# A change to a kernel

A Trainium2 kernel in raw Bass. Each change is traced through the code before it is run; then its result is given, and at the end why.

## The inputs

From the reference program:

~~~python
kernel_name = 'mk_gnn_resnorm_d2_gnn_r8_87a663'
~~~

The reference program's inputs, by name, type and shape:

~~~text
x: float32 [12500, 64]
src: int32 [200000]
dst: int32 [200000]
edge_attr_16: float32 [200000, 16]
L0_gnn_Wf1: float32 [128, 64]
L0_gnn_bf1: float32 [64]
L0_gnn_Ws1: float32 [128, 64]
L0_gnn_bs1: float32 [64]
L0_gnn_Wf2: float32 [128, 64]
L0_gnn_bf2: float32 [64]
L0_gnn_Ws2: float32 [128, 64]
L0_gnn_bs2: float32 [64]
L1_gnn_W0: float32 [64, 64]
L1_gnn_We0: float32 [16, 64]
L1_gnn_as0: float32 [1, 1, 64]
L1_gnn_ad0: float32 [1, 1, 64]
L1_gnn_ae0: float32 [1, 1, 64]
L1_gnn_b0: float32 [64]
L1_gnn_g0: float32 [64]
L1_gnn_beta0: float32 [64]
L1_gnn_W1: float32 [64, 64]
L1_gnn_We1: float32 [16, 64]
L1_gnn_as1: float32 [1, 1, 64]
L1_gnn_ad1: float32 [1, 1, 64]
L1_gnn_ae1: float32 [1, 1, 64]
L1_gnn_b1: float32 [64]
L1_gnn_gf: float32 [64]
L1_gnn_betaf: float32 [64]
~~~

## The kernel

This version passes the check below. Parts that the changes do not touch are left out, as marked.

~~~python
from contextlib import ExitStack
import concourse.bass as bass
from concourse import mybir
from concourse.alu_op_type import AluOpType as ALU
F32 = mybir.dt.float32
BF16 = mybir.dt.bfloat16
I32 = mybir.dt.int32
ACT = mybir.ActivationFunctionType
AX = mybir.AxisListType
ds = bass.ds
P = 128
N = 12500
E = 200000
C = 64
# ... lines 15 to 21 left out
GROUP = 4
UNROLL = 4
# ... lines 24 to 26 left out
ITER = GROUP * UNROLL
UNIT = 2 * GROUP
UNITS = STEPS // UNIT
BUNITS = P // UNIT
SETS = 2
CG_UNROLL = 4
CG_ITERS = UNITS // CG_UNROLL
# ... lines 34 to 38 left out
AW = C + 3
TW = C + 1
ACC_ROW, TAB_ROW, SPREAD_ROW, SPAN_ROW = 0, 32, 64, 96
HALF = P // 2
PARTS = 3
SLOT = 8
RING = UNROLL * GROUP * 2 * C
BIG = NB * 2 * C + RING
PREV, KEY, NEXT, SRC, AE = 0, 1, 1 + P, 2 + P, 2 + 2 * P
# ... lines 48 to 50 left out
def wait(eng, sem, value):
    if isinstance(value, int) and value <= 0:
        return
    eng.wait_ge(sem, value)
def flat(ap):
    return ap.rearrange("p o c -> p (o c)")
class Core:
    def __init__(self, nc, ctx):
# ... lines 59 to 61 left out
        self.rows = [ctx.enter_context(nc.semaphore(f"rows{i}")) for i in range(4)]
        self.row_base = [0] * 4
        self.x1_kept = ctx.enter_context(nc.semaphore("x1_kept"))
        def sb(name, shape, dt=F32):
            return ctx.enter_context(nc.sbuf_tensor(name, shape, dt))
# ... lines 67 to 69 left out
        self.wide = sb("wide", [P, NB * C + NB * AW])
        self.node_b = self.wide[:, 0:NB * C].rearrange("p (b c) -> p b c", c=C)
        self.acc = self.wide[:, NB * C:NB * (C + AW)].rearrange("p (b c) -> p b c", c=AW)
        self.src_idx = sb("src_idx", [P, STEPS + HALF], I32)
        self.dst_rel = sb("dst_rel", [P, STEPS])
# ... lines 75 to 78 left out
        self.onehot = sb("onehot", [P, UNROLL, GROUP, P])
        self.onehot_t = sb("onehot_t", [P, 2, GROUP, P])
        self.msg = sb("msg", [P, UNROLL, GROUP, AW])
# ... lines 82 to 85 left out
        self.iota = sb("iota", [P, P])
# ... lines 87 to 98 left out
        self.pairs = [ctx.enter_context(nc.psum_tensor(f"bank{2 * i}{2 * i + 1}", [P, 2, 512], F32)) for i in range(4)]
        self.psum = [self.pairs[i // 2][:, i % 2, :] for i in range(8)]
        self.zero_bf = sb("zero_bf", [1, P], BF16)
# ... lines 102 to 110 left out
    def sem(self, name):
        handle = self.cur[0].enter_context(self.nc.semaphore(name))
        self.cur[1].append(handle)
        return handle
# ... lines 115 to 120 left out
class Chain:
    def __init__(self, eng, sem, base=0):
        self.eng, self.sem, self.base, self.n = eng, sem, base, 0
    def __call__(self, ins):
        self.n += 1
        ins.then_inc(self.sem, 1)
        self.eng.wait_ge(self.sem, self.base + self.n)
def load_nodes(eng, dst, x, sem):
    full = (NB - 1) * P
    eng.dma_start(dst[:, 0:NB - 1, :], x[0:full, :].rearrange("(b p) c -> p b c", p=P)).then_inc(sem, 16)
    eng.dma_start(dst[0:LAST, NB - 1, :], x[full:N, :]).then_inc(sem, 16)
def setup(k, a):
    nc = k.nc
    k.next_stage()
    s_const, s_pad, s_int = k.sem("set_const"), k.sem("set_pad"), k.sem("set_int")
    s_we, s_w, s_x, s_ea = k.sem("set_edge_weights"), k.sem("set_weights"), k.sem("set_x"), [k.sem("set_ea0"), k.sem("set_ea1")]
    s_rows, s_thr, s_cmp, s_cnt = k.sem("set_rows"), k.sem("set_thr"), k.sem("set_cmp"), k.sem("set_cnt")
    s_trow, s_tcol, s_tidx = k.sem("set_trow"), k.sem("set_tcol"), k.sem("set_tidx")
    s_part, s_blank_ea, s_store = k.sem("set_part"), k.sem("set_blank_ea"), [k.sem("set_store0"), k.sem("set_store1")]
    s_g, s_rel, s_tr, s_out = k.setup_rows, k.sem("set_rel"), k.sem("set_tr"), k.sem("set_out")
    s_wt, s_wtc, s_wv, s_wvc = k.sem("set_wt"), k.sem("set_wtc"), k.sem("set_wv"), k.sem("set_wvc")
    s_ch, s_gw, s_src = k.sem("set_chain"), k.sem("set_gw"), k.sem("set_src")
    s_rb, s_kept = k.sem("set_rel_bf"), [k.sem("set_kept0"), k.sem("set_kept1")]
    s_t, s_tc, s_mq, s_q = (k.sem("set_q_" + x) for x in ("turned", "turned_sb", "far", "copied"))
    s_qst = [k.sem(f"set_q_store{i}") for i in range(3)]
    units = table_units()
    xt = k.work[:, 1240:1240 + 2 * OCT * C].rearrange("p (u j e) -> p u j e", u=2, e=P)
    q_stage = [words.rearrange("p (b c) -> p b c", c=2 * C) for words in (
        k.onehot_t[:, :, :, :].rearrange("p u i c -> p (u i c)"), k.onehot[:, 1:3].rearrange("p u i c -> p (u i c)"),
        k.msg[:, :, :, :].rearrange("p u i c -> p (u i c)")[:, 0:OCT * 2 * C])]
# ... lines 151 to 183 left out
    rel_bf = [k.onehot[:, 0, i, 0:P // 2].bitcast(BF16) for i in range(2)]
# ... lines 185 to 192 left out
    with nc.Block() as block:
        @block.gpsimd
        def _(pool):
# ... lines 196 to 201 left out
            nc.gpsimd.iota(tile1, pattern=[[P, CH]], base=1, channel_multiplier=1, allow_small_or_imprecise_dtypes=True).then_inc(s_const, 1)
            nc.gpsimd.iota(iota_s, pattern=[[1, STEPS]], base=0, channel_multiplier=0, allow_small_or_imprecise_dtypes=True).then_inc(s_const, 1)
# ... lines 204 to 206 left out
            nc.gpsimd.iota(k.iota[:, :], pattern=[[1, P]], base=0, channel_multiplier=0, allow_small_or_imprecise_dtypes=True).then_inc(s_const, 1)
            nc.gpsimd.iota(k.iota_col[:, :], pattern=[[0, 1]], base=0, channel_multiplier=1, allow_small_or_imprecise_dtypes=True).then_inc(s_const, 1)
            nc.gpsimd.iota(step_col, pattern=[[P, CH]], base=0, channel_multiplier=1, allow_small_or_imprecise_dtypes=True).then_inc(s_const, 1)
            nc.gpsimd.iota(first, pattern=[[P, CH]], base=-P, channel_multiplier=0, allow_small_or_imprecise_dtypes=True).then_inc(s_const, 1)
            nc.gpsimd.memset(k.ones_row[:, :], 1.0).then_inc(s_const, 1)
            nc.gpsimd.memset(k.ones_sq[:, :], 1.0).then_inc(s_const, 1)
            nc.gpsimd.memset(k.zero_bf[:, :], 0.0).then_inc(s_const, 1)
# ... lines 214 to 267 left out
        def _(act):
            def load(duo):
                to, done = ea[duo % 2], s_ea[duo % 2]
                for c in range(2 * duo, min(2 * duo + 2, CH)):
                    t0 = c * P
                    if c < CH - 1:
                        act.dma_start(to[:, c % 2], a["edge_attr_16"][t0 * P:(t0 + P) * P, :].rearrange("(p e) d -> p e d", e=P)).then_inc(done, 16)
                    else:
                        act.dma_start(to[0:part, c % 2], a["edge_attr_16"][t0 * P:FULL * P, :].rearrange("(p e) d -> p e d", e=P)).then_inc(done, 16)
                        act.dma_start(to[part:part + 1, c % 2, 0:tail, :], a["edge_attr_16"][FULL * P:E, :].rearrange("(p e) d -> p e d", p=1)).then_inc(done, 16)
# ... lines 278 to 287 left out
            for l in range(2):
                for h, m in enumerate("fs"):
                    big = a[f"L0_gnn_W{m}{l + 1}"]
                    for half in (slice(0, C), slice(C, 2 * C)):
                        w(k.wc[half, l, h * C:(h + 1) * C], big[0:C, :])
                        w(k.wc[half, l, (2 + h) * C:(3 + h) * C], big[C:2 * C, :])
                    w(k.bias[:, l, h * C:(h + 1) * C], a[f"L0_gnn_b{m}{l + 1}"].rearrange("(p c) -> p c", p=1).broadcast_to([P, C]))
            for j, v in enumerate(("b0", "g0", "beta0", "b1", "gf", "betaf")):
                w(k.gvec[:, j, :], a["L1_gnn_" + v].rearrange("(p c) -> p c", p=1).broadcast_to([P, C]))
            def keep(u):
                count = units[u][1]
                act.wait_ge(s_t, u + 1)
                wait(act, s_mq, 2 * (u - 1))
                nc.scalar.activation(xt[:, u % 2, 0:count // 2, :], k.psum[u % 2][:, 0:count * C].rearrange("p (j e) -> p j e", e=P),
                                     ACT.Copy).then_inc(s_tc, 1)
# ... lines 303 to 313 left out
            for duo in range(DUOS + 1):
# ... lines 315 to 319 left out
                for b in batches_after(duo):
                    act.wait_ge(s_tr, b + 1)
                    bank = k.psum[b % 2]
                    nc.scalar.activation(k.dst_rel[:, b * P:(b + 1) * P], bank[:, 0:P], ACT.Copy).then_inc(s_out, 1)
# ... lines 324 to 329 left out
        def _(v):
# ... lines 331 to 334 left out
            for l in range(2):
                link(nc.vector.tensor_copy(aeb[:, l, :], att[:, 3 * l + 2:3 * l + 3].broadcast_to([C, P])))
# ... lines 337 to 361 left out
            for row, width in ((TAB_ROW, 2 * C), (SPREAD_ROW, 2 * PARTS)):
                link(nc.vector.tensor_scalar(k.offsets[row:row + 1, :], b_row, float(NB - 1), float(width), ALU.min, ALU.mult))
            by_unit = b_row.rearrange("p (u i) -> p u i", i=UNIT)
            at_unit = k.offsets[ACC_ROW:ACC_ROW + 1, :].rearrange("p (u i) -> p u i", i=UNIT)
            link(nc.vector.tensor_scalar(at_unit[:, :, 1], by_unit[:, :, 0], float(NB - 1), float(AW), ALU.min, ALU.mult))
            link(nc.vector.tensor_scalar(base, by_unit[:, :, 0], float(NB - UNIT), None, ALU.min))
            link(nc.vector.tensor_scalar(at_unit[:, :, 0], base, float(AW), None, ALU.mult))
            link(nc.vector.scalar_tensor_tensor(by_unit, by_unit, float(NB - 1), base.unsqueeze(2).broadcast_to([1, UNITS, UNIT]), ALU.min, ALU.subtract))
# ... lines 370 to 376 left out
            def parts(duo):
                c0, c1 = 2 * duo, min(2 * duo + 2, CH)
                v.wait_ge(s_ea[duo % 2], 16 * (4 * (duo // 2 + 1) // 2))
                for d in range(D):
                    for l in range(2):
                        to = rows[:, c0:c1, AE + l * P:AE + (l + 1) * P]
                        from_ = ea[duo % 2][:, 0:c1 - c0, :, d]
                        wait(v, s_part, duo * TERMS + 2 * d + l - 1)
                        if d == 0:
                            nc.vector.tensor_scalar(to, from_, vb[:, l, d:d + 1], None, ALU.mult).then_inc(s_part, 1)
                        else:
                            nc.vector.scalar_tensor_tensor(to, from_, vb[:, l, d:d + 1], to, ALU.mult, ALU.add).then_inc(s_part, 1)
# ... lines 389 to 410 left out
        def _(pe):
# ... lines 412 to 438 left out
            turn = turn_units(k, pe, units, s_t, s_tc)
            turn(0)
            for u in range(len(units)):
                if u + 1 < len(units):
                    turn(u + 1)
                pe.wait_ge(s_tc, u + 1)
# ... lines 445 to 457 left out
def turn_units(k, pe, units, s_t, s_tc):
    def turn(u):
        first, count = units[u]
        wait(pe, s_tc, u - 1)
        for j in range(count // 2):
            pair = k.node_a[:, first + 2 * j:first + 2 * j + 2, :].rearrange("p b c -> p (b c)")
            last_one = k.nc.tensor.transpose(k.psum[u % 2][:, j * P:(j + 1) * P], pair, k.ident[:, :])
        last_one.then_inc(s_t, 1)
    return turn
def table_products(k, layer, count, banks, xt, column, done):
    for i in range(count):
        j, odd = i // 2, i % 2
        half = slice(odd * C, odd * C + C)
        last_one = k.nc.tensor.matmul(banks[odd][:, j * 2 * C:(j + 1) * 2 * C], xt[half, j, :],
                                      k.wc[half, layer, column:column + 2 * C], start=True, stop=True)
        if i >= count - 2:
            last_one.then_inc(done, 1)
def cg_tables(k, layer):
# ... lines 476 to 478 left out
    s_t, s_tc, s_mq, s_even, s_odd, s_st = (k.sem(n + x) for x in ("turned", "turned_sb", "far", "even", "odd", "store"))
# ... lines 480 to 482 left out
    units = table_units()
# ... lines 484 to 490 left out
    with nc.Block() as block:
        @block.tensor
        def _(pe):
            turn = turn_units(k, pe, units, s_t, s_tc)
            turn(0)
            for u in range(len(units)):
                if u < last:
                    turn(u + 1)
                pe.wait_ge(s_tc, u + 1)
# ... lines 500 to 503 left out
        def _(act):
            def keep(u):
                count = units[u][1]
                act.wait_ge(s_t, u + 1)
                wait(act, s_mq, 2 * (u - 1))
                nc.scalar.activation(xt[:, u % 2, 0:count // 2, :], k.psum[u % 2][:, 0:count * C].rearrange("p (j e) -> p j e", e=P),
                                     ACT.Copy).then_inc(s_tc, 1)
# ... lines 511 to 515 left out
                nc.scalar.activation(*rows_of(u, 0), ACT.Copy).then_inc(s_even, 1)
        @block.vector
        def _(v):
            for u in range(len(units)):
                v.wait_ge(s_mq, 2 * u + 2)
                nc.vector.tensor_copy(*rows_of(u, 1)).then_inc(s_odd, 1)
        @block.sync
        def _(sp):
            k.clear_old(sp)
            stores = 0
            for lo in range(0, len(units), STORE_UNITS):
                hi = min(lo + STORE_UNITS, len(units))
                b0, b1 = units[lo][0], units[hi - 1][0] + units[hi - 1][1]
                sp.wait_ge(s_even, hi)
                sp.wait_ge(s_odd, hi)
# ... lines 531 to 548 stand in the diff
    return last_one
def counts(eng, first, lo, hi):
    return {c: first + c if isinstance(first, int) else eng.snap(first + c) for c in range(lo, hi + 1)}
def rel_slots(words):
    return [words[:, q * UNIT * P:(q + 1) * UNIT * P].bitcast(BF16) for q in range(2)]
def rel_row(k, pair):
    return k.rel_rows.rearrange("(q s) e -> q (s e)", s=2 * UNIT)[ds(pair, 1), :].broadcast_to([P, 2 * UNIT * P])
def rel_unit(slot, unit):
    return slot[:, unit * UNIT * P:(unit + 1) * UNIT * P]
def by_set(t):
    return [t[:, 2 * j:2 * j + 2].rearrange("p u i c -> p (u i) c") for j in range(SETS)]
def pipelined(eng, iterations, emit):
    emit(0, True, False)
    with eng.Fori(1, iterations) as it:
        emit(it, False, False)
    emit(iterations, False, True)
def stages(u, first, last, *lagged):
    for lag, stage in lagged:
        c = u - lag
        if not (first and c < 0) and not (last and c >= 0):
            stage(c)
def cg_edges(k, layer):
    nc = k.nc
    k.next_stage()
    n = f"cge{layer}_"
    (s_zero, s_S, s_T, s_X0, s_X, s_ln, s_softf, s_softs, s_sig, s_msg, s_agg, s_acc, s_idx, s_act) = (
        k.sem(n + x) for x in ("zero", "onehot", "onehot_t", "pre_half", "pre", "ln", "soft_f", "soft_s", "sig", "msg", "agg", "acc", "idx", "act"))
    s_row, row_base = k.rows, list(k.row_base)
# ... lines 577 to 583 stand in the diff
    xt = k.work[:, 0:2 * OCT * C].rearrange("p (u j e) -> p u j e", u=2, e=P)
    ring = k.big[:, NB * 2 * C:NB * 2 * C + RING].rearrange("p (u i c) -> p u i c", u=UNROLL, c=2 * C)
    acc = k.wide[:, NB * C:NB * (C + AW)]
    rel = rel_slots(k.wide[:, 0:CG_UNROLL * GROUP * P])
    at = CG_UNROLL * GROUP * P
    turned = by_set(k.wide[:, at:at + UNROLL * GROUP * P].rearrange("p (u i c) -> p u i c", u=UNROLL, c=P))
    soft = by_set(k.work[:, 0:UNROLL * GROUP * P].rearrange("p (u i c) -> p u i c", u=UNROLL, c=2 * C))
    onehot, msg = by_set(k.onehot), by_set(k.msg)
    pre = [k.pairs[j][:, :, :].rearrange("p u (i c) -> p (u i) c", c=2 * C) for j in range(SETS)]
    agg = [k.pairs[SETS + j][:, :, :].rearrange("p u c -> p (u c)") for j in range(SETS)]
    width = AW if layer == 0 else C
    f_half, s_half = slice(0, C), slice(C, 2 * C)
    def banks(u):
        at = 2 + u % 3 * 2
        return k.psum[at:at + 2]
    with nc.Block() as block:
        @block.sync
        def _(sp):
            k.clear_old(sp)
            def fetch(it):
                for q in range(2):
                    wait(sp, s_T, (it - 1) * CG_UNROLL + 2 * q + 2 if not isinstance(it, int) or it else 0)
# ... lines 606 to 611 left out
        def _(pool):
            def batch(b):
                for s in range(P):
                    group = s // GROUP
                    if s % GROUP == 0:
                        wait(pool, (s_X0, s_X)[group % 2], b * BUNITS + ((group - UNROLL) // 2 + 1))
                        pool.sem_inc(s_turn, 1)
                    if s % HALF == HALF // 2:
                        start = b * P + (HALF if s < HALF else P)
                        other = (HALF if s < HALF else 0)
                        nc.gpsimd.tensor_copy(k.idx_stage[:, other:other + HALF], k.src_idx[:, ds(start, HALF)]).then_inc(s_idx, 1)
# ... lines 623 to 625 left out
                    pool.indirect_dma_start(out=ring[:, group % UNROLL, s % GROUP, :], out_offset=None, in_=k.q_table,
                                            in_offset=bass.IndirectOffsetOnAxis(ap=k.idx_stage[:, s:s + 1], axis=0)).then_inc(s_row[group % UNROLL], 16)
            nc.gpsimd.tensor_copy(k.idx_stage[:, 0:HALF], k.src_idx[:, 0:HALF]).then_inc(s_idx, 1)
            batch(0)
            with pool.Fori(1, NBATCH) as b:
                batch(b)
        @block.vector
        def _(v):
            nc.vector.memset(k.acc, 0.0).then_inc(s_acc, 1)
            if layer == 0:
                nc.vector.memset(k.msg[:, :, :, C + 2:C + 3], 1.0).then_inc(s_zero, 1)
            for u, (first, count) in enumerate(units):
                v.wait_ge(s_mp, 2 * u + 2)
                for odd in range(2):
# ... lines 640 to 645 stand in the diff
                    start, = load_offsets(k, v, ACC_ROW, it * (CG_UNROLL * UNIT) + c * UNIT, 1, (NB - UNIT) * AW)
                    wait(v, s_agg, n[c + 1])
                    wait(v, s_acc, n[c + 1])
                    to = acc[:, ds(start, UNIT * AW)].rearrange("p (i c) -> p i c", c=AW)[:, :, 0:width]
# ... lines 650 to 656 stand in the diff
                    nc.vector.tensor_scalar(turned[c % SETS].rearrange("p i c -> p (i c)"), rel_unit(rel[c // 2], c % 2), k.iota_col[:, :], None, ALU.is_equal).then_inc(s_T, 1)
                def softs(c):
                    j = c % SETS
                    wait(v, s_ln, n[c + 1])
                    nc.vector.scalar_tensor_tensor(soft[j][:, :, f_half], pre[j][:, :, f_half], 0.0, soft[j][:, :, f_half], ALU.min, ALU.subtract).then_inc(s_softf, 1)
                    nc.vector.scalar_tensor_tensor(soft[j][:, :, s_half], pre[j][:, :, s_half], 0.0, soft[j][:, :, s_half], ALU.max, ALU.add).then_inc(s_softs, 1)
                def message(c):
                    j = c % SETS
                    wait(v, s_sig, n[c + 1])
                    wait(v, s_softs, n[c + 1])
                    nc.vector.tensor_tensor(msg[j][:, :, 0:C], soft[j][:, :, f_half], soft[j][:, :, s_half], ALU.mult).then_inc(s_msg, 1)
                for u in range(CG_UNROLL):
                    stages(u, first, last, (3, add), (1, spread), (0, onehot_t), (1, softs), (1, message))
            pipelined(v, CG_ITERS, iteration)
        @block.scalar
        def _(act):
            act.preload_act_table_set("natural_log_exp_and_others")
            for u, (first, count) in enumerate(units):
                act.wait_ge(s_t, u + 1)
                wait(act, s_mp, 2 * (u - 1))
                nc.scalar.activation(xt[:, u % 2, 0:count // 2, :], k.psum[u % 2][:, 0:count * C].rearrange("p (j e) -> p j e", e=P),
                                     ACT.Copy).then_inc(s_tc, 1)
            def iteration(it):
                n = counts(act, it * CG_UNROLL, -1, 4)
                for c in range(CG_UNROLL):
                    j = c % SETS
# ... lines 683 to 690 left out
                    if layer == 0:
                        wait(act, s_agg, n[c - 1])
                        nc.scalar.activation(msg[j][:, :, C:C + 2], k.ae[:, ds(it * (CG_UNROLL * UNIT) + c * UNIT, UNIT), :], ACT.Copy)
# ... lines 694 to 699 left out
        def _(pe):
            def iteration(it, first, last):
                n = counts(pe, it * CG_UNROLL, -2, 4)
                gathered = it * (CG_UNROLL // SETS * 16 * GROUP)
                blocks, slots = {}, {}
                def form(c, half):
                    j, u = c % SETS, 2 * (c % SETS) + half
                    if half == 0:
                        blocks[c] = load_offsets(k, pe, TAB_ROW, it * (CG_UNROLL * UNIT) + c * UNIT, UNIT, (NB - 1) * 2 * C)
                    pe.wait_ge(s_row[u], gathered + (16 * GROUP * (c // SETS + 1) + row_base[u]))
                    if half == 0:
                        wait(pe, s_softs, n[c - 1])
                    nc.tensor.matmul(k.psum[u][:, :], k.ident[:, :], ring[:, u].rearrange("p i c -> p (i c)"), start=True, stop=False)
                    if half == 0:
                        wait(pe, s_T, n[c + 1])
                    for i in range(GROUP):
                        last_one = nc.tensor.matmul(k.psum[u][:, i * P:(i + 1) * P], turned[j][:, half * GROUP + i, :],
                                                    p_tab[:, ds(blocks[c][half * GROUP + i], 2 * C)], start=False, stop=i == GROUP - 1)
                    last_one.then_inc((s_X0, s_X)[half], 1)
                def segment_sum(c, half):
                    j = c % SETS
                    if half == 0:
                        wait(pe, s_acc, n[c])
                        open_span(nc, k, k.pairs[SETS + j])
                        wait(pe, s_msg, n[c + 1])
                        wait(pe, s_S, n[c + 1])
                    slots = load_offsets(k, pe, SPAN_ROW, it * (CG_UNROLL * UNIT) + c * UNIT + half * GROUP, GROUP, (UNIT - 1) * P)
                    for i in range(GROUP):
                        s = half * GROUP + i
                        nc.tensor.matmul(agg[j][:, ds(slots[i], width)], onehot[j][:, s, :],
                                                    msg[j][:, s, 0:width], start=False, stop=False)
                    if half:
                        close_span(nc, k, k.pairs[SETS + j]).then_inc(s_agg, 1)
                for u in range(CG_UNROLL):
                    stages(u, first, last, (0, lambda c: form(c, 0)), (2, lambda c: segment_sum(c, 1)),
                           (0, lambda c: form(c, 1)), (1, lambda c: segment_sum(c, 0)))
            turn = turn_units(k, pe, units, s_t, s_tc)
            turn(0)
            for u in range(len(units)):
                if u + 1 < len(units):
                    turn(u + 1)
                pe.wait_ge(s_tc, u + 1)
                wait(pe, s_p, 2 * (u - 2))
                table_products(k, layer, units[u][1], banks(u), xt[:, u % 2], 0, s_mp)
            pe.wait_ge(s_p, 2 * len(units))
# ... lines 745 to 747 left out
class LayerNorm:
    def __init__(self, k, n, sq):
        self.k, self.sq = k, sq
        self.s_ch, self.s_cent, self.s_sq, self.s_var, self.s_std, self.s_done = (
            k.sem(f"{n}ln_{x}") for x in ("chain", "centred", "squared", "var", "std", "done"))
        self.mean, self.var = k.node_col[:, 0, :], k.node_col[:, 1, :]
    def vector(self, v, prepare):
# ... lines 755 to 758 left out
        def wide(vec, i):
            b0, b1 = CHUNKS[i]
            return vec[:, b0:b1].unsqueeze(2).broadcast_to([P, b1 - b0, C])
# ... lines 762 to 800 left out
def cg_finish(k, layer, x):
# ... lines 802 to 804 left out
    s_blank, s_x, s_sum, s_pos = (k.sem(n + c) for c in ("blank", "x", "sum", "positive"))
# ... lines 806 to 808 left out
    with nc.Block() as block:
        @block.vector
        def _(v):
# ... lines 812 to 814 left out
            if layer == 0:
                for i in range(len(CHUNKS)):
                    add(i)
                nc.vector.tensor_copy(k.loop_sum[:, :, :], k.acc[:, :, C:AW])
# ... lines 819 to 847 left out
def gat_tables(k, layer):
# ... lines 849 to 851 left out
    s_t, s_tc, s_m, s_even, s_odd, s_keep, s_st, s_ch = (
        k.sem(n + x) for x in ("turned", "turned_sb", "m", "even", "odd", "kept", "store", "chain"))
# ... lines 854 to 857 left out
    units = table_units()
# ... lines 859 to 869 left out
    with nc.Block() as block:
        @block.tensor
        def _(pe):
            turn = turn_units(k, pe, units, s_t, s_tc)
            turn(0)
            for u, (first, count) in enumerate(units):
                if u < last:
                    turn(u + 1)
                pe.wait_ge(s_tc, u + 1)
                wait(pe, s_even, u - 2)
                wait(pe, s_odd, u - 2)
                for i in range(count):
                    half = slice(i % 2 * C, i % 2 * C + C)
                    last_one = nc.tensor.matmul(banks(u)[i % 2][:, i // 2 * P:i // 2 * P + C + 2], xt[half, u % 2, i // 2, :],
                                                k.gw[half, layer, :], start=True, stop=True)
# ... lines 885 to 887 left out
        def _(act):
            def keep(u):
                count = units[u][1]
                act.wait_ge(s_t, u + 1)
                wait(act, s_m, 2 * (u - 1))
                nc.scalar.activation(xt[:, u % 2, 0:count // 2, :], k.psum[u % 2][:, 0:count * C].rearrange("p (j e) -> p j e", e=P),
                                     ACT.Copy).then_inc(s_tc, 1)
# ... lines 895 to 927 left out
                b0, b1 = blocks(lo, hi)
                sp.wait_ge(s_even, hi)
                sp.wait_ge(s_odd, hi)
                sp.dma_start(rows[:, b0:b1, :], stage[:, b0:b1, 0:TW]).then_inc(s_st, 16)
            sp.wait_ge(s_st, 16 * len(parts))
            if layer == 0:
                sp.wait_ge(k.x1_kept, 16 * len(CHUNKS))
def gat_edges(k, layer):
    nc = k.nc
    k.next_stage()
    n = f"gat{layer}_e_"
    (s_zero, a_T, a_X, s_sc, s_x3, s_x3c, s_cc, s_cr, s_tu, s_tub, s_dif, s_exp, s_w, s_wt, s_wsw,
     s_fb, s_fv, s_fe, s_done, e_S, e_m, e_w, e_agg, e_acc, s_ch, s_idx) = (
        k.sem(n + x) for x in (
# ... lines 942 to 948 stand in the diff
    s_turn = k.sem(n + "turn")
    s_rel = [k.sem(f"{n}rel{q}") for q in range(2)]
    acc = k.wide[:, NB * C:NB * (C + AW)]
    buf = [k.big[:, i * P * TW:(i + 1) * P * TW].rearrange("p (s c) -> p s c", c=TW) for i in range(2)]
    w = k.work
    x3 = w[:, 0:3 * P].rearrange("p (j s) -> p j s", s=P)
    x3t = w[:, 3 * P:6 * P].rearrange("p (j e) -> p j e", e=P)
    valid, vneg = w[:, 6 * P:7 * P], w[:, 7 * P:8 * P]
    neq = w[:, 8 * P:9 * P + 1]
    pen = w[:, 9 * P + 8:10 * P + 9]
    fwd = w[:, 11 * P:12 * P]
    seg = w[:, 12 * P:13 * P]
    far = w[:, 13 * P:14 * P]
    wx = w[:, 14 * P:16 * P].rearrange("p (j e) -> p j e", e=P)
    cols = w[:, 18 * P:18 * P + 4]
    carry = w[:, 18 * P + 4:18 * P + 6]
    fac = w[:, 18 * P + 6:18 * P + 7]
    single = w[:, 18 * P + 7:18 * P + 8]
    fpair = w[0:1, 18 * P + 8:18 * P + 10]
    at = 2 * P * TW
    t_row = k.big[0:1, at:at + P + 1]
    u_row = k.big[0:1, at + 136:at + 136 + P + 1]
    crow = k.big[0:1, at + 272:at + 272 + 4 * P]
    at += 272 + 4 * P
    rel = rel_slots(k.big[:, at:at + 2 * UNIT * P])
# ... lines 974 to 979 stand in the diff
    wsw = [words.rearrange("p (s j) -> p s j", j=2) for words in (w[:, 16 * P:18 * P], k.big[:, at:at + 2 * P])]
    near = k.pairs[0][:, :, :].rearrange("p u c -> p (u c)")
    bank_ad = near.rearrange("p (s j) -> p s j", j=SLOT)
    near_sb = k.onehot_t[:, 1, 0:2, :].rearrange("p i c -> p (i c)").rearrange("p (s j) -> p s j", j=2)
    LINKS = 28
    spread_bf = k.spread_bf[:, :, :].rearrange("p b j -> p (b j)")
    BIT = BUNITS // GAT_UNROLL
    OUTER = (NBATCH - 1) // 2
    def over_batches(eng, batch):
        batch(-1, 1, -1)
        batch(0, 0, 0)
        with eng.Fori(0, OUTER - 1) as j:
            batch(j * 2 + 1, 1, j)
            batch(j * 2 + 2, 0, j + 1)
# ... lines 994 to 1003 left out
    with nc.Block() as block:
# ... lines 1005 to 1016 left out
        def _(pool):
            def batch(b, p, turn):
                for s in range(P):
                    half = s // HALF
                    if s % UNIT == 0:
                        if isinstance(b, int) and b < 2:
                            wait(pool, a_X, b * BUNITS + s // UNIT - 1)
                        else:
                            wait(pool, e_m, (b - 2) * BUNITS + (s // UNIT + 1))
                        pool.sem_inc(s_turn, 1)
                    if s == HALF // 2:
# ... lines 1028 to 1030 left out
                        nc.gpsimd.tensor_copy(k.idx_stage[:, HALF:P], k.src_idx[:, ds(b * P + HALF, HALF)]).then_inc(s_idx, 1)
                    if s == HALF + HALF // 2:
                        pool.wait_ge(s_gat[p][0], turn * (16 * HALF) + (16 * HALF + gat_base[p][0]))
                        pool.sem_inc(s_turn, 1)
                        nc.gpsimd.tensor_copy(k.idx_stage[:, 0:HALF], k.src_idx[:, ds(b * P + P, HALF)]).then_inc(s_idx, 1)
                    if s % HALF == 0:
                        pool.wait_ge(s_idx, b * 2 + half + 1)
                        pool.sem_inc(s_turn, 1)
                    pool.indirect_dma_start(out=buf[p][:, s, :], out_offset=None, in_=k.xl_table,
                                            in_offset=bass.IndirectOffsetOnAxis(ap=k.idx_stage[:, s:s + 1], axis=0)).then_inc(s_gat[p][half], 16)
            nc.gpsimd.tensor_copy(k.idx_stage[:, 0:HALF], k.src_idx[:, 0:HALF]).then_inc(s_idx, 1)
            batch(0, 0, 0)
            batch(1, 1, 0)
            with pool.Fori(1, OUTER) as j:
                batch(j * 2, 0, j)
                batch(j * 2 + 1, 1, j)
            batch(NBATCH - 1, 0, OUTER)
        @block.vector
        def _(v):
            nc.vector.memset(k.acc, 0.0).then_inc(e_acc, 1)
# ... lines 1051 to 1056 stand in the diff
                nc.vector.tensor_scalar(turned[c].rearrange("p i c -> p (i c)"), rel_unit(rel[slot], c), k.iota_col[:, :], None, ALU.is_equal).then_inc(a_T, 1)
            def turn_first(pair):
                for slot in range(2):
                    n = counts(v, pair * 2 * GAT_UNROLL + slot * GAT_UNROLL, -1, 0)
                    for c in range(GAT_UNROLL):
                        turn_onehot(c, slot, pair, n)
            turn_first(0)
            with v.Fori(1, BIT // 2) as pair:
                turn_first(pair)
            def near_copy(b, link):
                v.wait_ge(a_X, b * BUNITS + BUNITS)
                link(nc.vector.tensor_copy(near_sb, bank_ad[:, :, 0:2]))
                link(nc.vector.tensor_tensor(near_sb, near_sb, bank_ad[:, :, 2:4], ALU.add))
                nc.vector.tensor_tensor(near_sb, near_sb, bank_ad[:, :, 4:6], ALU.add).then_inc(s_near, 1)
            def scores(b, p, turn, link):
                gather = buf[p]
                key = k.keys[:, ds(b * (P + 2), P + 2)]
                rel = k.dst_rel[:, ds(b * P, P)]
# ... lines 1075 to 1084 left out
                v.wait_ge(s_near, b + 1)
                for half in range(2):
                    v.wait_ge(s_gat[p][half], turn * (16 * HALF) + (16 * HALF + gat_base[p][half]))
                link(nc.vector.tensor_tensor(x3[:, 0, :], gather[:, :, C], near_sb[:, :, 0], ALU.add))
                link(nc.vector.tensor_tensor(x3[:, 0, :], x3[:, 0, :], k.ae[:, ds(b * P, P), layer], ALU.add))
                link(nc.vector.scalar_tensor_tensor(x3[:, 0, :], x3[:, 0, :], SLOPE, x3[:, 0, :], ALU.mult, ALU.max))
                nc.vector.tensor_copy(x3[:, 2, :], near_sb[:, :, 1])
                link(nc.vector.tensor_tensor(x3[:, 1, :], x3[:, 0, :], near_sb[:, :, 1], ALU.max))
                link(nc.vector.tensor_tensor(x3, x3, valid.unsqueeze(1).broadcast_to([P, 3, P]), ALU.mult))
                nc.vector.tensor_tensor(x3, x3, vneg.unsqueeze(1).broadcast_to([P, 3, P]), ALU.add).then_inc(s_sc, 1)
# ... lines 1095 to 1106 left out
            def differences(b, link):
                key = k.keys[:, ds(b * (P + 2), P + 2)]
                rel = k.dst_rel[:, ds(b * P, P)]
# ... lines 1110 to 1121 left out
            def factors(b, link):
# ... lines 1123 to 1125 left out
                nc.vector.tensor_scalar(fac, k.iota_col[:, :], k.psum[5][:, 9:10], k.psum[5][:, 8:9], ALU.is_equal, ALU.mult).then_inc(s_fe, 1)
            def rescale(b):
                start, = load_offsets(k, v, ACC_ROW, b * P + 1, 1, (NB - 1) * AW)
                v.wait_ge(s_fe, 2 * b + 2)
                v.wait_ge(e_acc, b * BUNITS + 1)
                to = acc[:, ds(start, C + 1)]
                nc.vector.tensor_scalar(to, to, fac, None, ALU.mult).then_inc(s_done, 1)
            def batch(b, p, turn):
                first_unit = b * BUNITS
                gather = buf[p]
                link = Chain(v, s_ch, (b + 1) * LINKS)
                def sums(it, first, last):
                    n = counts(v, first_unit + it * GAT_UNROLL, -2, 1)
                    ahead = counts(v, first_unit + it * GAT_UNROLL + 2 * BUNITS, -1, 0)
                    step = (b * BIT + it) * ITER
                    def add(c):
                        start, = load_offsets(k, v, ACC_ROW, step + c * UNIT, 1, (NB - UNIT) * AW)
                        wait(v, e_agg, n[c + 1])
                        wait(v, e_acc, n[c + 1])
                        to = acc[:, ds(start, UNIT * AW)].rearrange("p (i c) -> p i c", c=AW)[:, :, 0:C + 2]
                        nc.vector.tensor_tensor(to, to, sums_of[c % SETS].rearrange("p (i c) -> p i c", c=P)[:, :, 0:C + 2], ALU.add).then_inc(e_acc, 1)
                    def message(c):
                        s = it * ITER + c * UNIT
                        wait(v, e_agg, n[c - 1])
# ... lines 1150 to 1156 stand in the diff
                        if spreads(b):
                            stages(u, first, last, (0, lambda c: turn_onehot(c, it % 2, (b + 2) * (BIT // 2) + it // 2, ahead)))
                if not begins(b):
                    rescale(b)
                if not ends(b):
                    near_copy(b + 1, link)
                if not begins(b):
                    v.wait_ge(s_done, b + 1)
                    v.wait_ge(s_wsw, b + 1)
                for it in range(BIT + 1):
                    sums(it, it == 0, it == BIT)
                    if not ends(b):
                        after = dict(zip(("scores", "max", "carries", "differences", "factors"), (5, 6, 7, BIT, BIT) if late(b) else (1, 3, 4, 5, 6)))
                        if it == after["scores"]:
# ... lines 1171 to 1182 left out
        def _(act):
# ... lines 1184 to 1197 left out
            def batch(b, p, turn):
                first_unit = b * BUNITS
                def sums(it):
                    n = counts(act, first_unit + it * GAT_UNROLL, -1, 0)
                    def weigh(c):
                        s = it * ITER + c * UNIT
                        wait(act, e_agg, n[c - 1])
                        nc.scalar.activation(msg[c % SETS][:, :, C:C + 2], wsw[p][:, s:s + UNIT, :], ACT.Copy).then_inc(e_w, 1)
# ... lines 1206 to 1223 left out
        def _(pe):
            def expand(it, step, column, c):
                at = load_offsets(k, pe, SPREAD_ROW, step + c * UNIT, UNIT, (NB - 1) * 2 * PARTS)
                pe.wait_ge(a_T, it * GAT_UNROLL + c + 1)
                for i in range(UNIT):
                    last_one = nc.tensor.matmul(near[:, ds(column + (c * UNIT + i) * SLOT, 2 * PARTS)], turned[c % SETS][:, i, :],
                                                spread_bf[:, ds(at[i], 2 * PARTS)], start=True, stop=True)
# ... lines 1231 to 1249 left out
            def factor_all(b):
                pe.wait_ge(s_fb, 2 * b + 2)
                nc.tensor.matmul(k.psum[5][:, 8:10], k.ones_row[:, :], fpair, start=True, stop=True).then_inc(s_fv, 1)
            def weights_t(b):
                pe.wait_ge(s_w, b + 1)
                for j in range(2):
                    last = nc.tensor.transpose(k.psum[4][:, j * P:(j + 1) * P], wx[:, j, :], k.ident[:, :])
                last.then_inc(s_wt, 1)
            def batch(b, p, turn):
                first_unit = b * BUNITS
                def sums(it, first, last):
                    n = counts(pe, first_unit + it * GAT_UNROLL, -1, 1)
                    step = (b * BIT + it) * ITER
                    def segment_sum(c):
# ... lines 1264 to 1276 stand in the diff
                            stages(u, first, last, (1, segment_sum))
                        if spreads(b):
                            stages(u, first, last, (1, lambda c: expand((b + 2) * BIT + it, (b * BIT + it) * ITER + 2 * P, it * ITER * SLOT, c)))
                        if not ends(b):
                            if (it, u) == ((6, 0) if late(b) else (2, 1)):
                                scores_t(b + 1)
                            if (it, u) == ((7, 0) if late(b) else (4, 0)):
                                ends_t(b + 1)
                            if (it, u) == ((BIT, 1) if late(b) else (5, 0)):
                                carries_t(b + 1)
                            if (it, u) == ((BIT, 1) if late(b) else (6, 0)):
                                factor_all(b + 1)
                            if (it, u) == ((BIT, 1) if late(b) else (7, 1)):
                                weights_t(b + 1)
                if spreads(b):
                    pe.wait_ge(s_near, b + 2)
# ... lines 1293 to 1295 left out
def gat_finish(k, layer, out):
# ... lines 1297 to 1299 left out
    s_ch, s_fill, s_sum, s_cent, s_sq, s_sqsum, s_var, s_std, s_y, s_x, s_xb, s_res, s_st = (
        k.sem(n + x) for x in ("chain", "fill", "colsum", "centred", "squared", "sqsum", "var", "std", "scaled", "x1", "x1_beta", "residual", "store"))
# ... lines 1302 to 1310 left out
    def over_nodes(vec, i):
        return vec.unsqueeze(1).broadcast_to([P, CHUNKS[i][1] - CHUNKS[i][0], C])
    def over_chan(vec, i):
        b0, b1 = CHUNKS[i]
        return vec[:, b0:b1].unsqueeze(2).broadcast_to([P, b1 - b0, C])
# ... lines 1316 to 1319 left out
    with nc.Block() as block:
        @block.vector
        def _(v):
            link = Chain(v, s_ch)
            def signal(ins, i, sem):
                if i < last:
                    ins.then_inc(sem, 1)
                    return
                link(ins)
                nc.vector.tensor_scalar(a[:, NB - 1, :], a[:, NB - 1, :], k.row_mask[:, :], None, ALU.mult).then_inc(sem, 1)
            link(nc.vector.tensor_scalar(selfw, k.loop_sum[:, :, 2], 0.0, None, ALU.is_equal))
# ... lines 1331 to 1385 left out
        if layer == 1:
            @block.gpsimd
            def _(pool):
                pool.wait_ge(s_x, 16)
                nc.gpsimd.tensor_tensor(k.node_b, k.node_b, beta.unsqueeze(1).broadcast_to([P, NB, C]), ALU.add).then_inc(s_xb, 1)
# ... lines 1391 to 1423 left out
def kernel(**inputs):
# ... lines 1425 to 1429 left out
    for name in _INS:
        arr = np.ascontiguousarray(inputs[name])
        arrays["in_" + name] = arr
        aps[name] = nc.dram_tensor("in_" + name, arr.shape, mybir.dt.from_np(arr.dtype), kind="ExternalInput").ap()
# ... lines 1434 to 1437 left out
~~~

## The check

Each version is built for the chip and then run in the instruction-level simulator with its race detector on. The run must end, and the outputs must be finite and agree with the reference within bounds. A version can fail by a data race, a semaphore race, a deadlock, NaN or inf, wrong values, a read of memory that it has not written, or a refusal by the build. The simulator fills memory that was never written with NaN and refuses most reads of bytes that still belong to an earlier tile.

## Change 1, to the kernel above

~~~diff
--- before.py
+++ after.py
@@ -531,18 +531,19 @@
                 sp.dma_start(q_rows[:, b0:b1, :], q_stage[:, b0:b1, :]).then_inc(s_st, 16)
                 stores += 1
             sp.wait_ge(s_st, 16 * stores)
-def build_onehot(nc, k, to, s):
-    return nc.vector.tensor_tensor(to, k.iota[:, :].unsqueeze(1).broadcast_to([P, UNIT, P]),
-                                   k.dst_rel[:, ds(s, UNIT)].unsqueeze(2).broadcast_to([P, UNIT, P]), ALU.is_equal)
+def build_onehot(nc, k, numbers, to, s):
+    pieces, size = numbers.shape[1], numbers.shape[2]
+    return nc.vector.tensor_tensor(to.rearrange("p i (q c) -> p i q c", c=size), numbers.unsqueeze(1).broadcast_to([P, UNIT, pieces, size]),
+                                   k.dst_rel[:, ds(s, UNIT)].unsqueeze(2).unsqueeze(3).broadcast_to([P, UNIT, pieces, size]), ALU.is_equal)
 def load_offsets(k, eng, row, first, count, top):
     _, values = k.nc.values_load_multi_w_load_instructions(
         k.offsets[row:row + 1, ds(first, count)], engines=[eng.engine], min_val=0, max_val=top,
         skip_runtime_bounds_check_because="setup takes the minimum with the last block's offset")
     return values
-def open_span(nc, k, pair):
+def open_span(nc, k, pair, width=AW):
     for half in range(2):
-        nc.tensor.matmul(pair[:, half, :].rearrange("p (i c) -> p i c", c=P)[:, :, 0:AW], k.zero_bf[:, :],
-                         k.zero_bf[:, 0:AW].unsqueeze(1).broadcast_to([1, GROUP, AW]), start=True, stop=False)
+        nc.tensor.matmul(pair[:, half, :].rearrange("p (i c) -> p i c", c=P)[:, :, 0:width], k.zero_bf[:, :],
+                         k.zero_bf[:, 0:width].unsqueeze(1).broadcast_to([1, GROUP, width]), start=True, stop=False)
 def close_span(nc, k, pair):
     for half in range(2):
         last_one = nc.tensor.matmul(pair[:, half, 0:1], k.zero_bf[:, :], k.zero_bf[:, 0:1], start=False, stop=True)
@@ -577,7 +578,8 @@
     k.row_base = [r + UNITS // SETS * GROUP * 16 for r in row_base]
     s_turn = k.sem(n + "turn")
     s_rel = [k.sem(f"{n}rel{q}") for q in range(2)]
-    s_t, s_tc, s_mp, s_p = (k.sem(n + x) for x in ("turned", "turned_sb", "near", "p"))
+    s_t, s_tc, s_mp, s_p, s_num = (k.sem(n + x) for x in ("turned", "turned_sb", "near", "p", "numbers"))
+    numbers = k.pairs[SETS][:, 0, :].rearrange("p (i c) -> p i c", c=P)[:, :, P - P // GROUP:P]
     units = table_units()
     p_tab = k.big[:, 0:NB * 2 * C]
     p_blocks = p_tab.rearrange("p (b c) -> p b c", c=2 * C)
@@ -640,6 +642,9 @@
                     nc.vector.tensor_tensor(p_blocks[:, first + odd:first + count:2, :],
                                             banks(u)[odd][:, 0:count * C].rearrange("p (b c) -> p b c", c=2 * C),
                                             k.bias[:, layer, :].unsqueeze(1).broadcast_to([P, count // 2, 2 * C]), ALU.add).then_inc(s_p, 1)
+            v.wait_ge(s_p, 2 * len(units))
+            nc.vector.tensor_copy(numbers, k.iota[:, :].rearrange("p (q c) -> p q c", q=GROUP)).then_inc(s_num, 1)
+            v.wait_ge(s_num, 1)
             def iteration(it, first, last):
                 n = counts(v, it * CG_UNROLL, -3, 3)
                 def add(c):
@@ -650,7 +655,7 @@
                     nc.vector.tensor_tensor(to, to, agg[c % SETS].rearrange("p (i c) -> p i c", c=P)[:, :, 0:width], ALU.add).then_inc(s_acc, 1)
                 def spread(c):
                     wait(v, s_agg, n[c - 1])
-                    build_onehot(nc, k, onehot[c % SETS], it * (CG_UNROLL * UNIT) + c * UNIT).then_inc(s_S, 1)
+                    build_onehot(nc, k, numbers, onehot[c % SETS], it * (CG_UNROLL * UNIT) + c * UNIT).then_inc(s_S, 1)
                 def onehot_t(c):
                     v.wait_ge(s_rel[c // 2], it * 16 + 16)
                     wait(v, s_X, n[c - 1])
@@ -942,7 +947,8 @@
             "zero", "a_onehot_t", "a_spread", "scores", "scores_t", "scores_t_sb", "cols", "rows",
             "carry", "carry_t", "diff", "exp", "weights", "weights_t", "weights_sb", "factor_ps", "factor_log", "factor",
             "rescaled", "e_onehot", "e_msg", "e_weights", "e_agg", "e_acc", "chain", "idx"))
-    s_near = k.sem(n + "near_sb")
+    s_near, s_num = k.sem(n + "near_sb"), k.sem(n + "numbers")
+    numbers = k.psum[4][:, 3 * P:4 * P].unsqueeze(1)
     s_gat, gat_base = [k.rows[0:2], k.rows[2:4]], [k.row_base[0:2], k.row_base[2:4]]
     turns = [(NBATCH + 1) // 2, NBATCH // 2]
     k.row_base = [r + turns[i // 2] * HALF * 16 for i, r in enumerate(k.row_base)]
@@ -974,6 +980,7 @@
     at += 2 * UNIT * P
     turned = by_set(k.big[:, at:at + UNROLL * GROUP * P // 2].bitcast(BF16).rearrange("p (u i c) -> p u i c", u=UNROLL, c=P))
     onehot, msg = by_set(k.onehot), by_set(k.msg)
+    streamed = [k.msg[:, 2 * j:2 * j + 2].rearrange("p u i c -> p (u i c)") for j in range(SETS)]
     sum_pair = [k.pairs[1], k.pairs[3]]
     sums_of = [pair[:, :, :].rearrange("p u c -> p (u c)") for pair in sum_pair]
     at += UNROLL * GROUP * P // 2
@@ -1051,6 +1058,8 @@
             nc.vector.memset(t_row[:, P:P + 1], BIG_NEG).then_inc(s_zero, 1)
             nc.vector.memset(u_row[:, P:P + 1], BIG_NEG).then_inc(s_zero, 1)
             v.wait_ge(s_zero, 2)
+            nc.vector.tensor_copy(numbers, k.iota[:, :].unsqueeze(1)).then_inc(s_num, 1)
+            v.wait_ge(s_num, 1)
             def turn_onehot(c, slot, pair, n):
                 v.wait_ge(s_rel[slot], pair * 16 + 16)
                 wait(v, a_X, n[c - 1])
@@ -1150,7 +1159,7 @@
                         nc.vector.tensor_tensor(msg[c % SETS][:, :, 0:C], gather[:, s:s + UNIT, 0:C],
                                                 wsw[p][:, s:s + UNIT, 0:1].broadcast_to([P, UNIT, C]), ALU.mult).then_inc(e_m, 1)
                     def spread(c):
-                        build_onehot(nc, k, onehot[c % SETS], step + c * UNIT).then_inc(e_S, 1)
+                        build_onehot(nc, k, numbers, onehot[c % SETS], step + c * UNIT).then_inc(e_S, 1)
                     for u in range(GAT_UNROLL):
                         if not begins(b):
                             stages(u, first, last, (2, add), (0, message), (0, spread))
@@ -1264,13 +1273,14 @@
                         j = c % SETS
                         slots = load_offsets(k, pe, SPAN_ROW, step + c * UNIT, UNIT, (UNIT - 1) * P)
                         wait(pe, e_acc, n[c])
-                        open_span(nc, k, sum_pair[j])
+                        open_span(nc, k, sum_pair[j], P)
                         wait(pe, e_m, n[c + 1])
                         wait(pe, e_w, n[c + 1])
                         wait(pe, e_S, n[c + 1])
                         for i in range(UNIT):
-                            nc.tensor.matmul(sums_of[j][:, ds(slots[i], C + 2)], onehot[j][:, i, :],
-                                                        msg[j][:, i, 0:C + 2], start=False, stop=False)
+                            columns = min(P, (UNIT - i) * AW)
+                            nc.tensor.matmul(sums_of[j][:, ds(slots[i], columns)], onehot[j][:, i, :],
+                                                        streamed[j][:, i * AW:i * AW + columns], start=False, stop=False)
                         close_span(nc, k, sum_pair[j]).then_inc(e_agg, 1)
                     for u in range(GAT_UNROLL):
                         if not begins(b):
~~~

### Trace

1. The hunks, in order.
 - `build_onehot` takes `numbers` and builds a 4-D compare. `open_span` gains `width=AW`.
 - cg_edges: new semaphore `s_num`, and `numbers` in `k.pairs[2][:, 0, :]` (bank 4), columns 96..127 of each 128-column block, shape [P,4,32].
 - cg vector: wait on `s_p`, copy iota into `numbers`, wait on `s_num`; `spread` passes `numbers`.
 - gat_edges: `s_num`, and `numbers` in `k.psum[4][:, 384:512]`, shape [P,1,128]; `streamed`, a flat view of `k.msg` per set; a copy before the one-hots; `spread` passes `numbers`.
 - gat tensor: `open_span(..., P)`, and matmuls stream up to 128 columns.

2. Shapes. In cg, `pieces, size` = 4, 32. `to` becomes [P,8,4,32], `numbers` broadcasts with a step of 0 over 8, 128 over 4 and 1 over 32, and `dst_rel` broadcasts over 4 and 32. Piece q at column q*128+96 holds iota 32q..32q+31, and lands at one-hot columns 32q+c, as before. In gat, 1 and 128 give the old compare. One PSUM input and one SBUF input are legal for VectorE, and an fp32 PSUM write is too.

3. Does the cg copy overwrite live products? Bank 4 serves `banks(u)` for u%3 = 1. `v.wait_ge(s_p, 2 * len(units))` follows every bias add, so all reads of the products are complete, and those reads themselves waited on `s_mp`. The tensor queue also has `pe.wait_ge(s_p, 2 * len(units))`. Its first touch of bank 4 afterwards is `open_span` for c=0, at u=1 behind `form(1,0)`, which waits for `s_T` >= 2. `onehot_t(1)` is issued after `v.wait_ge(s_num, 1)`, so the copy has landed.

4. Do later cg matmuls destroy `numbers`? `open_span` writes columns 0..66 of each block, the sums write slot*128 plus at most 67, and `close_span` writes column 0. The PSUM page of the Trainium skill says a first matmul clears bits over the bank and not data, so columns 96..127 keep their numbers. No byte overlap.

5. gat streaming. For i=0..6, (8-i)*67 is at least 134, so 128 columns; for i=7, 67. The source ends at i*67+128: for i=6 that is 530, within 536. The target ends at 7*128+128 = 1024, the pair's end, and each block stays in one bank. Are the streamed elements written? Columns 0..63 come from `message`, and 64..65 from `weigh`, both waited for all 8 steps. Column 66 (`C+2`) was set to 1.0 in cg layer 0 by the printed memset, and no printed gat line rewrites it. The extra columns 66..127 are zeroed by width P; `add` reads 0..65. Sums are unchanged.

6. gat `numbers` values. Sums use pairs 1 and 3, banks 2, 3, 6 and 7; `near` uses banks 0 and 1. `weights_t` writes bank 4 columns 0..255, below 384. Lines 1231 to 1249 are left out, so other writers of bank 4 cannot be checked there.

7. Question: can cg's `spread` read bank 4 while TensorE writes it? `spread(c)` waits only for `s_agg >= c-1`, so sums 0..c-2 are complete. Sum c-1 may be open. Previously both inputs lay in SBUF, so this did not involve a bank.
 Trip c=1, vector step u=2: `add(-1)` is skipped in the first trip, then `spread(1)` waits for `s_agg >= 0`, which is nothing. It reads bank 4 for 8*128 = 1024 elements.
 Tensor, step u=1: `segment_sum(0,0)` waits for `s_acc >= 0`, opens banks 4 and 5, then waits for `s_msg >= 1` and `s_S >= 1`. `message(0)` is the last vector instruction of step u=1, immediately ahead of `spread(1)`. Its completion releases four matmuls into `agg[0]` at `slots[0..3]`. The first step of a unit normally has slot 0, which is bank 4.
 So the first half's matmuls and `spread(1)` are released by the same event, and neither waits for the other.

8. Does anything indirect order them? The second half, `segment_sum(0,1)`, sits behind `form(2,0)`, which waits for `s_T >= 3`; `onehot_t(2)` follows `spread(1)` on the vector queue, so the second half is behind. `open_span(0)` sits behind `form(1,0)` with `s_T >= 2`, and `onehot_t(1)` follows `spread(0)`, so it does not meet `spread(0)`. The first half has no such guard: `form(1,1)` ahead of it waits only for gathered rows.
 Middle trip, c=5: vector step 6 runs `add(3)`, which needs `s_agg >= 4`, then `spread(5)`. `segment_sum(4,0)` follows sum 3 on the tensor queue and needs `s_msg >= 5`, from `message(4)` just before. The same overlap, on bank 4 again.
 For even c the open sum is set 1, banks 6 and 7, so only odd c is exposed. The last odd trip repeats it.

9. Is this overlap a fault when the columns are disjoint? The PSUM page says a TensorE write and a VectorE read in one bank and quadrant collide even at different columns, and that the chip does not arbitrate. All 128 partitions take part, so every quadrant is shared. The printed passing code gives the two evacuating engines separate banks in the table stages and guards `add` against `open_span` by `s_acc`; the new read has neither.

10. gat shows a second case. `weights_t(b+1)` writes bank 4 after `s_w`, at (7,1), while vector `spread` for batch b reads columns 384..511 of that bank. The printed `spread` has no wait on `s_wt`, and `weights_t` none on `e_S`. A possible overlap, met later than cg.

11. Semaphores. `s_num` has one increment of 1 in each stage and one wait on the same engine; no cycle is added, and existing counts do not move.

12. Weighing: bytes, shapes and values close, so wrong values, unwritten reads and deadlock are unlikely. The open fault is `spread(c)` for odd c in bank 4 against the first half of sum c-1, met at c=1 in the first cg_edges stage and nearly certain in time, since one completion releases both. The forecast is a bank conflict. The remaining doubt is whether the detector judges by bank or by byte; by byte, the printed lines would hold.

Verdict before the run: it fails with a data race (chance of passing: 42 in 100).

### Result

The version failed with a data race.

~~~text
PsumBankConflict: PSUM bank conflict (core 0): DVE READ(bank45) and the earlier PE WRITE(bank45) both use PSUM bank 4, partitions 0-31, and nothing orders them: the earlier instruction is PE instruction #440 and engine DVE is only synchronized with PE instructions through #429.
Prior Instruction I-3343 :  PE Matmult out=[dt.float32@bank45_set:[[1024, 128], [128, 4], [1, 67]]] in=[dt.bfloat16@zero_bf_set:[[128, 1], [0, 4], [1, 67]], dt.bfloat16@zero_bf_set:[[128, 1], [1, 128]]] start_tensor_calc=True stop_tensor_calc=False tile_size=(32, 128) tile_position=(0, 0) 
Current Instruction I-2619 : DVE TensorTensor out=[dt.float32@onehot_set+1024:[[2048, 128], [1, 1024]]] in=[dt.float32@bank45_set+96:[[1024, 128], [0, 8], [128, 4], [1, 32]], dt.float32@dst_rel_set+8:[[1664, 128], [1, 8], [0, 4], [0, 32]]] op=AluOpType.is_equal  update:S[cge0_onehot]++1
~~~

## Trying a fix

Step 7 found it: `dst_rel_set+8` with `onehot_set+1024` is `spread(1)`, reading bank 4. PE #440 is the `zero_bf` opening of sum 0, unordered past #429. Each read needs a closed bank: its own set's, held until `s_S`. Step 10's gat case gets the same cure.

~~~diff
--- before.py
+++ after.py
@@ -580,5 +580,5 @@
     s_rel = [k.sem(f"{n}rel{q}") for q in range(2)]
     s_t, s_tc, s_mp, s_p, s_num = (k.sem(n + x) for x in ("turned", "turned_sb", "near", "p", "numbers"))
-    numbers = k.pairs[SETS][:, 0, :].rearrange("p (i c) -> p i c", c=P)[:, :, P - P // GROUP:P]
+    numbers = [k.pairs[SETS + j][:, 0, :].rearrange("p (i c) -> p i c", c=P)[:, :, P - P // GROUP:P] for j in range(SETS)]
     units = table_units()
     p_tab = k.big[:, 0:NB * 2 * C]
@@ -644,6 +644,7 @@
                                             k.bias[:, layer, :].unsqueeze(1).broadcast_to([P, count // 2, 2 * C]), ALU.add).then_inc(s_p, 1)
             v.wait_ge(s_p, 2 * len(units))
-            nc.vector.tensor_copy(numbers, k.iota[:, :].rearrange("p (q c) -> p q c", q=GROUP)).then_inc(s_num, 1)
-            v.wait_ge(s_num, 1)
+            for j in range(SETS):
+                nc.vector.tensor_copy(numbers[j], k.iota[:, :].rearrange("p (q c) -> p q c", q=GROUP)).then_inc(s_num, 1)
+            v.wait_ge(s_num, SETS)
             def iteration(it, first, last):
                 n = counts(v, it * CG_UNROLL, -3, 3)
@@ -656,5 +657,5 @@
                 def spread(c):
                     wait(v, s_agg, n[c - 1])
-                    build_onehot(nc, k, numbers, onehot[c % SETS], it * (CG_UNROLL * UNIT) + c * UNIT).then_inc(s_S, 1)
+                    build_onehot(nc, k, numbers[c % SETS], onehot[c % SETS], it * (CG_UNROLL * UNIT) + c * UNIT).then_inc(s_S, 1)
                 def onehot_t(c):
                     v.wait_ge(s_rel[c // 2], it * 16 + 16)
@@ -726,7 +727,7 @@
                     if half == 0:
                         wait(pe, s_acc, n[c])
+                        wait(pe, s_S, n[c + 1])
                         open_span(nc, k, k.pairs[SETS + j])
                         wait(pe, s_msg, n[c + 1])
-                        wait(pe, s_S, n[c + 1])
                     slots = load_offsets(k, pe, SPAN_ROW, it * (CG_UNROLL * UNIT) + c * UNIT + half * GROUP, GROUP, (UNIT - 1) * P)
                     for i in range(GROUP):
@@ -949,5 +950,6 @@
             "rescaled", "e_onehot", "e_msg", "e_weights", "e_agg", "e_acc", "chain", "idx"))
     s_near, s_num = k.sem(n + "near_sb"), k.sem(n + "numbers")
-    numbers = k.psum[4][:, 3 * P:4 * P].unsqueeze(1)
+    summed = P - P // GROUP
+    numbers = [k.pairs[i][:, 0, :].rearrange("p (i c) -> p i c", c=P)[:, :, summed:P] for i in (1, 3)]
     s_gat, gat_base = [k.rows[0:2], k.rows[2:4]], [k.row_base[0:2], k.row_base[2:4]]
     turns = [(NBATCH + 1) // 2, NBATCH // 2]
@@ -1059,6 +1061,7 @@
             nc.vector.memset(u_row[:, P:P + 1], BIG_NEG).then_inc(s_zero, 1)
             v.wait_ge(s_zero, 2)
-            nc.vector.tensor_copy(numbers, k.iota[:, :].unsqueeze(1)).then_inc(s_num, 1)
-            v.wait_ge(s_num, 1)
+            for j in range(SETS):
+                nc.vector.tensor_copy(numbers[j], k.iota[:, :].rearrange("p (q c) -> p q c", q=GROUP)).then_inc(s_num, 1)
+            v.wait_ge(s_num, SETS)
             def turn_onehot(c, slot, pair, n):
                 v.wait_ge(s_rel[slot], pair * 16 + 16)
@@ -1160,5 +1163,5 @@
                                                 wsw[p][:, s:s + UNIT, 0:1].broadcast_to([P, UNIT, C]), ALU.mult).then_inc(e_m, 1)
                     def spread(c):
-                        build_onehot(nc, k, numbers, onehot[c % SETS], step + c * UNIT).then_inc(e_S, 1)
+                        build_onehot(nc, k, numbers[c % SETS], onehot[c % SETS], step + c * UNIT).then_inc(e_S, 1)
                     for u in range(GAT_UNROLL):
                         if not begins(b):
@@ -1274,10 +1277,10 @@
                         slots = load_offsets(k, pe, SPAN_ROW, step + c * UNIT, UNIT, (UNIT - 1) * P)
                         wait(pe, e_acc, n[c])
-                        open_span(nc, k, sum_pair[j], P)
+                        wait(pe, e_S, n[c + 1])
+                        open_span(nc, k, sum_pair[j], summed)
                         wait(pe, e_m, n[c + 1])
                         wait(pe, e_w, n[c + 1])
-                        wait(pe, e_S, n[c + 1])
                         for i in range(UNIT):
-                            columns = min(P, (UNIT - i) * AW)
+                            columns = min(summed, (UNIT - i) * AW)
                             nc.tensor.matmul(sums_of[j][:, ds(slots[i], columns)], onehot[j][:, i, :],
                                                         streamed[j][:, i * AW:i * AW + columns], start=False, stop=False)
~~~

Unit c's compare reads its own set's bank after sum c-2 closed, and `open_span` for c waits for that compare. The moved waits already preceded the sums, so no cycle appears. In gat the numbers leave bank 4 for columns 96..127 of the sum banks, so streaming is cut to 96 columns. The remaining risk is a left-out gat line using those banks or columns, or a fault in the streamed reads that the first conflict hid; both seem small. Chance of passing: 87 in 100.

The patched version passed the check.

The pass confirms that a copy per set, with the `s_S` and `e_S` waits ahead of `open_span`, closes the conflict; it was not run on a chip. This cures the fault. In gat it gives up opening a span while its unit's compare still runs, and gat streams at most 96 columns in place of 128. In cg the `s_T` wait of `form(c + 1, 0)` already put `open_span` for unit c behind that unit's compare, except for the last unit, where no `form` follows. There the bank of its own set is what separates `spread(1)` from sum 0. The gat hunks were not run alone, so neither the bank 4 overlap there nor the need to mend it is proven.

## Why change 1 failed

The deciding rule is in the message and in the PSUM page of the Trainium skill: TensorE and VectorE accesses must be ordered per bank and 32-partition quadrant, not per byte, so disjoint columns do not help. Before the change `spread` read `k.iota` in SBUF and touched no bank, so `open_span` could run beside it unguarded; only `add` read the sums, ordered by `s_agg` and `s_acc`.

A chip is exposed to harm: the PSUM page says overlapping accesses raise `PSUM_COLLISION` and mostly give the reader wrong data.

The trace in hindsight. Steps 7 to 9 decided it. The trace blamed the four data matmuls after `s_msg`; the message names the earlier `open_span(0)`, which step 8 tested only against `spread(0)`, leaving `spread(1)` out.

The first result settles step 12's doubt: the detector judges by bank, not by byte.

Step 10's second hazard, `weights_t(b+1)` against the gat `spread` in bank 4, was not reached. The patched version does not have it, since its gat numbers lie in banks 2 and 6, which the sums use. Step 6 and the column-66 argument of step 5 rested partly on left-out lines; step 7's slot 0 was a guess.

To carry over. When a constant is moved into spare columns of a PSUM bank that another engine uses, check that each read of it is ordered with every access of another engine to that bank and quadrant, zeroing matmuls included, since disjoint columns do not help.
